# A change to a kernel

A Trainium2 kernel in Tile for eight cores. Each change is traced through the code before it is run; then its result is given, and at the end why.

## The inputs

From the reference program:

~~~python
kernel_name = 'mk_macaron_d1_jaxref_r8_a9ba8a'
_drawn_inputs = setup_float32
def setup_float32(seed: int=0):
    np.random.seed(seed)
    _w = jnp.asarray
    def _L0_attn_setup():
        import jax, jax.numpy as jnp
        import numpy as np
        NUM_HEADS = 16
        key = jax.random.key(0)
        x = jax.random.normal(key, (4, 256, 128), dtype=jnp.float32)
        return {'x': x}
    _L0_attn_in = _L0_attn_setup()
    def _L0_ffn_setup():
        import jax, jax.numpy as jnp
        import numpy as np
        D_MODEL = 128
        NUM_EXPERTS = 8
        TOP_K = 2
        B, S = (4, 256)
        key = jax.random.key(0)
        ks = jax.random.split(key, 7)
        scale_in = 1.0 / np.sqrt(D_MODEL)
        scale_hid = 1.0 / np.sqrt(2 * D_MODEL)
        return {'x': jax.random.normal(ks[0], (B, S, D_MODEL), dtype=jnp.float32), 'Wg': jax.random.normal(ks[1], (D_MODEL, NUM_EXPERTS), dtype=jnp.float32) * scale_in, 'bg': jnp.zeros((NUM_EXPERTS,), dtype=jnp.float32), 'W1': jax.random.normal(ks[2], (NUM_EXPERTS, D_MODEL, 2 * D_MODEL), dtype=jnp.float32) * scale_in, 'b1': jnp.zeros((NUM_EXPERTS, 2 * D_MODEL), dtype=jnp.float32), 'W2': jax.random.normal(ks[3], (NUM_EXPERTS, 2 * D_MODEL, D_MODEL), dtype=jnp.float32) * scale_hid, 'b2': jnp.zeros((NUM_EXPERTS, D_MODEL), dtype=jnp.float32)}
    _L0_ffn_in = _L0_ffn_setup()
    _d = {'L0_attn_x': _L0_attn_in['x'], 'L0_ffn_Wg': _L0_ffn_in['Wg'], 'L0_ffn_bg': _L0_ffn_in['bg'], 'L0_ffn_W1': _L0_ffn_in['W1'], 'L0_ffn_b1': _L0_ffn_in['b1'], 'L0_ffn_W2': _L0_ffn_in['W2'], 'L0_ffn_b2': _L0_ffn_in['b2']}
    _x0 = _d['L0_attn_x']
    _d['L0_attn_x'] = jax.random.normal(jax.random.fold_in(jax.random.key(0), 1), (16, 512, 128), dtype=_x0.dtype)
    del _x0
    return _d
def setup_float32(seed=0):
    import zlib
    import numpy as np
    out = dict(_drawn_inputs(seed))
    spreads = {'L0_ffn_bg': (0.0, 0.1), 'L0_ffn_b1': (0.0, 0.1), 'L0_ffn_b2': (0.0, 0.1)}
    factors = {}
    for name, (base, spread) in spreads.items():
        noise = np.random.default_rng([zlib.crc32(name.encode()), seed]).standard_normal(out[name].shape)
        drawn = base * np.exp(spread * noise) if base else spread * noise
        out[name] = jnp.asarray(drawn.astype(out[name].dtype))
    for name, factor in factors.items():
        out[name] = (out[name] * factor).astype(out[name].dtype)
    return out
def setup_inputs():
    return {k: jnp.asarray(v).astype(jnp.bfloat16) for k, v in setup_float32(0).items()}
~~~

## The kernel

This version passes the check below.

~~~python
import numpy as np
import ml_dtypes
import concourse.bass as bass
from concourse import mybir
BF = mybir.dt.bfloat16
F32 = mybir.dt.float32
AF = mybir.ActivationFunctionType
OP = mybir.AluOpType
AX = mybir.AxisListType
P = 128
NE = 8
NH = 16
SHIFT = 40.0
GUARD = 72.0
WARM = 30
def input_shard_spec():
    return {"L0_attn_x": (("core_a", "core_b", "hbm"), None, None)}
def _constants():
    ident = np.eye(P, dtype=np.float32)
    center = np.eye(P, dtype=np.float32)
    center[P - 1, :] = -1.0
    center[:, P - 1] = 0.0
    mean = np.full((P, P), -1.0 / 512.0, dtype=np.float32)
    last = np.zeros((P, P), dtype=np.float32)
    last[0, P - 1] = 1.0
    d = np.arange(P) % 32
    cols = np.zeros((P, 2), dtype=np.float32)
    cols[:, 0] = np.where(d < 8, GUARD / 0.5, 0.0)
    cols[:, 1] = d == 9
    return np.concatenate([ident, center, mean, last, cols], axis=1).astype(ml_dtypes.bfloat16)
def kernel(tc, ins, outs):
    nc = tc.nc
    x_in, out = ins["L0_attn_x"], outs[0]
    cst_dram = nc.inline_tensor(_constants(), name="cst")
    NCST = P * 4 + 2
    import contextlib
    with contextlib.ExitStack() as es:
        es.enter_context(tc.block(schedule_with_timeline_sim=True))
        cp = es.enter_context(tc.sbuf_pool(name="const", bufs=1))
        wk = es.enter_context(tc.sbuf_pool(name="work", bufs=2))
        sm = es.enter_context(tc.sbuf_pool(name="small", bufs=4))
        ep = es.enter_context(tc.sbuf_pool(name="e", bufs=1))
        ps_z = es.enter_context(tc.psum_pool(name="ps_z", bufs=2))
        ps_f = es.enter_context(tc.psum_pool(name="ps_f", bufs=1))
        ps_m = es.enter_context(tc.psum_pool(name="ps_m", bufs=1))
        dp = es.enter_context(tc.tile_pool(name="dram", bufs=2, space=bass.MemoryType.DRAM))
        sc_es = contextlib.ExitStack()
        ps_sc = sc_es.enter_context(tc.psum_pool(name="ps_sc", bufs=2))
        x0 = cp.tile([P, 4, P], BF, name="x0")
        nc.sync.dma_start(out=x0[:], in_=x_in[0, :, :].rearrange("(p k) d -> p k d", k=4))
        wgr = cp.tile([P, NE], BF, name="wgr")
        nc.sync.dma_start(out=wgr[:], in_=ins["L0_ffn_Wg"][:, :])
        x1in = cp.tile([P, 4, P], BF, name="x1in")
        nc.sync.dma_start(out=x1in[:], in_=x_in[1, :, :].rearrange("(p k) d -> p k d", k=4))
        bgr = cp.tile([1, NE], BF, name="bgr")
        nc.sync.dma_start(out=bgr[:], in_=ins["L0_ffn_bg"][:].rearrange("(o e) -> o e", o=1))
        cst = cp.tile([P, NCST], BF, name="cst")
        nc.scalar.dma_start(out=cst[:], in_=cst_dram[:, :])
        b1r = cp.tile([1, NE * 256], BF, name="b1r")
        nc.scalar.dma_start(out=b1r[:], in_=ins["L0_ffn_b1"][:, :].rearrange("(o e) h -> o (e h)", o=1))
        w1 = cp.tile([P, NE, 256], BF, name="w1")
        for q in range(2):
            nc.scalar.dma_start(out=w1[:, 4 * q : 4 * q + 4, :], in_=ins["L0_ffn_W1"][4 * q : 4 * q + 4, :, :].rearrange("e d h -> d e h"))
        b2 = cp.tile([P, P], BF, name="b2")
        nc.vector.memset(b2[:], 0.0)
        nc.sync.dma_start(out=b2[0:NE, :], in_=ins["L0_ffn_b2"][:, :])
        w2 = cp.tile([P, NE, 2, P], BF, name="w2")
        nc.sync.dma_start(out=w2[:], in_=ins["L0_ffn_W2"][:, :, :].rearrange("e (p c) d -> p e (c d)", c=2))
        xs_in = [x0, x1in]
        eps = cp.tile([P, 1], F32, name="eps")
        nc.vector.memset(eps[:], 1e-5)
        nshift = cp.tile([P, 1], F32, name="nshift")
        nc.vector.memset(nshift[:], -SHIFT)
        mhalf = cp.tile([P, 4, 1], F32, name="mhalf")
        nc.gpsimd.memset(mhalf[:], -0.5)
        ident = cst[:, 0:P]
        center = cst[:, P : 2 * P]
        ones = cst[:, 2 * P : 3 * P]
        lastrow = cst[0:1, 3 * P : 4 * P]
        gcols = cp.tile([P, 2], F32, name="gcols")
        nc.gpsimd.tensor_copy(gcols[:], cst[:, 4 * P : 4 * P + 2])
        hot = cp.tile([P, 1], BF, name="hot")
        nc.gpsimd.memset(hot[:], 1.0)
        ident32 = cp.tile([P, P], F32, name="ident32")
        nc.scalar.copy(ident32[:], ident)
        nc.scalar.preload_act_table_set("natural_log_exp_and_others")
        xa_s, cx_s = [], []
        for i in range(3):
            v = cp.tile([P, 4, P], F32, name=f"xa{i}")
            nc.gpsimd.memset(v[:, :, P - 1 : P], 1.0)
            xa_s.append(v)
            v = cp.tile([P, 4, P], BF, name=f"cx{i}")
            nc.gpsimd.memset(v[:], 0.0)
            cx_s.append(v)
        turn = [0]
        warm = cp.tile([P, 256], BF, name="warm")
        nc.vector.memset(warm[:], 0.0)
        def warm_up(n):
            w = ps_z.tile([P, 256], F32, tag="z", name="w")
            for _ in range(n):
                nc.tensor.matmul(w[:], lhsT=warm[:, 0:P], rhs=warm[:, 0:256], start=True, stop=True)
        def fill(n):
            w = ps_z.tile([P, 512], F32, tag="z", name="w")
            for _ in range(n):
                nc.tensor.matmul(w[:], lhsT=warm[:, 0:P], rhs=cst[:, 0:512], start=True, stop=True)
        wg = cp.tile([P, 2, NE], BF, name="wg")
        def prep_wg():
            t = ps_f.tile([P, NE], F32, tag="f", name="t")
            nc.tensor.matmul(t[:], lhsT=center, rhs=wgr[:], start=True, stop=False)
            nc.tensor.matmul(t[:], lhsT=lastrow, rhs=bgr[:], start=False, stop=True)
            nc.vector.tensor_copy(wg[:, 0, :], t[:])
            nc.vector.tensor_tensor(wg[:, 1, :], t[:], wg[:, 0, :], OP.subtract)
        w1c = cp.tile([P, NE, 2, P], BF, name="w1c")
        def prep_w1():
            for q in range(2):
                t = ps_sc.tile([P, 2, 512], F32, tag="sc", name="t")
                for i in range(2):
                    qq = 2 * q + i
                    nc.tensor.matmul(t[:, i, :], lhsT=center, rhs=w1[:, 2 * qq : 2 * qq + 2, :], start=True, stop=False)
                    nc.tensor.matmul(t[:, i, :], lhsT=lastrow, rhs=b1r[:, qq * 512 : qq * 512 + 512], start=False, stop=True)
                for i in range(2):
                    src = t[:, i, :].rearrange("q (e p c) -> q e c p", c=2, e=2)
                    dst = w1c[:, 4 * q + 2 * i : 4 * q + 2 * i + 2, :, :]
                    nc.scalar.copy(dst, src)
        xm = []
        va = cp.tile([P, 8, 4, 4, 32], BF, name="va")
        xhT = cp.tile([P, 8, 512], BF, name="xhT")
        mus = cp.tile([P, 8], F32, name="mus")
        over = cp.tile([P, 2], BF, name="over")
        def prep_attn_tiles():
            for g in range(4):
                nc.gpsimd.memset(va[:, 2 * g : 2 * g + 2], 0.0)
                nc.gpsimd.memset(va[:, 2 * g : 2 * g + 2, :, :, 8:9], 1.0)
            v = cp.tile([P, 4, 4, 512], BF, name="xm")
            for g in range(4):
                nc.gpsimd.memset(v[:, g], 0.0)
            xm.append(v)
        x1 = [cp.tile([P, 4, P], F32, name=f"x1_{b}") for b in range(2)]
        x2 = [cp.tile([P, 4, P], F32, name=f"x2_{b}") for b in range(2)]
        xo = [cp.tile([P, 4, P], BF, name=f"xo_{b}") for b in range(2)]
        def ln_stats(src, nk, pool_pow=False):
            st = sm.tile([P, nk, 6], F32, tag="st", name="st")
            mv = sm.tile([P, nk, 2], F32, tag="mv", name="mv")
            for k in range(nk):
                nc.vector.bn_stats(st[:, k, :], src[:, k, :])
            for k in range(nk):
                nc.vector.bn_aggr(mv[:, k, :], st[:, k, :])
            rs = sm.tile([P, nk, 1], F32, tag="rs", name="rs")
            if pool_pow:
                nc.gpsimd.tensor_scalar(out=rs[:], in0=mv[:, :, 1:2], scalar1=1e-5, scalar2=None, op0=OP.add)
                nc.gpsimd.tensor_tensor(rs[:], rs[:], mhalf[:, 0:nk, :], OP.pow)
            else:
                nc.scalar.activation(rs[:], mv[:, :, 1:2], AF.Ln, bias=eps[:])
                nc.scalar.activation(rs[:], rs[:], AF.Exp, scale=-0.5)
            return mv, rs
        def ffn_prep(src, tagp, busy=False, bcast=0):
            pool, tag = tagp
            nk = src.shape[1]
            N = nk * P
            mv, rs = ln_stats(src, nk, busy)
            i = turn[0] % 3
            turn[0] += 1
            xa, cx = xa_s[i], cx_s[i]
            for k in range(nk):
                nc.vector.tensor_scalar(out=xa[:, k, 0 : P - 1], in0=src[:, k, 0 : P - 1], scalar1=mv[:, k, 0:1], scalar2=rs[:, k, :], op0=OP.subtract, op1=OP.mult)
            pt = pool.tile([P, N], F32, tag=tag, name="pt")
            for k in range(nk):
                nc.tensor.transpose(pt[:, k * P : k * P + P], xa[:, k, :], ident32[:])
            xT = wk.tile([P, N], BF, tag="xT", name="xT", bufs=4)
            if busy:
                nc.vector.tensor_copy(xT[:], pt[:])
            else:
                nc.scalar.copy(xT[:], pt[:])
            xl = wk.tile([P, N], BF, tag="xl", name="xl")
            nc.vector.tensor_tensor(xl[:], pt[:], xT[:], OP.subtract)
            p = [xT]
            yield p
            lg = pool.tile([P, nk, NE], F32, tag=tag, name="lg")
            for k in range(nk):
                ks = slice(k * P, k * P + P)
                nc.tensor.matmul(lg[:, k, :], lhsT=xT[:, ks], rhs=wg[:, 0, :], start=True, stop=False)
                nc.tensor.matmul(lg[:, k, :], lhsT=xT[:, ks], rhs=wg[:, 1, :], start=False, stop=False)
                nc.tensor.matmul(lg[:, k, :], lhsT=xl[:, ks], rhs=wg[:, 0, :], start=False, stop=True)
            m8 = sm.tile([P, nk, 8], F32, tag="m8", name="m8")
            for k in range(nk):
                nc.vector.max(m8[:, k, :], lg[:, k, :])
            d = sm.tile([P, nk, NE], F32, tag="d", name="d")
            nc.vector.tensor_tensor(d[:], lg[:], m8[:, :, 0:1].to_broadcast([P, nk, NE]), OP.subtract)
            mk = sm.tile([P, nk, NE], F32, tag="mk", name="mk")
            nc.vector.tensor_tensor(mk[:], lg[:], m8[:, :, 1:2].to_broadcast([P, nk, NE]), OP.is_ge)
            ex = sm.tile([P, nk, NE], F32, tag="ex", name="ex")
            nc.scalar.activation(ex[:], d[:], AF.Exp)
            ew = sm.tile([P, nk, NE], F32, tag="ew", name="ew")
            nc.vector.tensor_tensor(ew[:], ex[:], mk[:], OP.mult)
            s = sm.tile([P, nk, 1], F32, tag="s", name="s")
            nc.vector.reduce_sum(s[:], ew[:], axis=AX.X)
            r = sm.tile([P, nk, 1], F32, tag="r", name="r")
            nc.vector.reciprocal(r[:], s[:])
            c32 = wk.tile([P, nk, NE], F32, tag="c32", name="c32", bufs=4)
            nc.vector.scalar_tensor_tensor(out=c32[:], in0=ew[:], scalar=0.5, in1=r[:].to_broadcast([P, nk, NE]), op0=OP.mult, op1=OP.mult)
            nc.vector.tensor_copy(cx[:, 0:nk, 0:NE], c32[:])
            p.extend([cx, c32])
            yield p
            ct = pool.tile([P, N], BF, tag=tag, name="ct")
            for k in range(nk):
                nc.tensor.transpose(ct[:, k * P : k * P + P], cx[:, k, :], ident)
            combT = wk.tile([P, N], BF, tag="combT", name="combT", bufs=4)
            nc.vector.tensor_copy(combT[:], ct[:])
            cb_all = None
            if bcast:
                cd = dp.tile([bcast, N], BF, tag="cd", name="cd")
                nc.gpsimd.dma_start(out=cd[:], in_=combT[NE - bcast : NE, :])
                cb_all = wk.tile([P, bcast, N], BF, tag="cball", name="cball", bufs=1)
                nc.gpsimd.dma_start(out=cb_all[:], in_=cd[:].rearrange("(o e) n -> o (e n)", o=1).to_broadcast([P, bcast * N]))
            p.extend([combT, cb_all])
            yield p
        class Ffn:
            def __init__(self, src, dst, prep, ytag, how, split=False):
                self.src, self.dst, self.prep, self.ytag, self.how = src, dst, prep, ytag, how
                self.nk = src.shape[1]
                self.split = split
                self.N = self.nk * P
                self.y = self.acc = None
                self.base = src
                self.h = {}
                self.xe = {}
            def second(self, out_t, h, e, first, last):
                for k in range(self.nk):
                    for c in range(2):
                        nc.tensor.matmul(out_t[:, k, :], lhsT=h[:, c, k * P : k * P + P], rhs=w2[:, e, c, :], start=(first and c == 0), stop=(last and c == 1), skip_group_check=True)
            def z(self, e, zt, wide, eng, cs=(0, 1)):
                N, nk, how = self.N, self.nk, self.how[e]
                if 0 in cs:
                    self.cb(e)
                    self.h[e] = wk.tile([P, 2, N], BF, tag="h", name="h", bufs=4)
                xe, h = self.xe[e], self.h[e]
                w = 2 if wide else 1
                for c0 in range(0, 2, w):
                    if c0 not in cs:
                        continue
                    z = zt[0].tile([P, w, N], F32, tag=zt[1], name="z", bufs=2)
                    for c in range(w):
                        nc.tensor.matmul(z[:, c, :], lhsT=w1c[:, e, c0 + c, :], rhs=xe[:], start=True, stop=True)
                    hs = h[:, c0 : c0 + w, :]
                    if how == "s":
                        cbs = self.prep[4][:, e - NE + self.prep[4].shape[1], :]
                        nc.vector.scalar_tensor_tensor(out=hs, in0=z[:], scalar=0.0, in1=cbs.unsqueeze(1).to_broadcast([P, w, N]), op0=OP.max, op1=OP.mult)
                    elif eng == "v":
                        nc.vector.tensor_scalar(out=hs, in0=z[:], scalar1=0.0, scalar2=None, op0=OP.max)
                    else:
                        nc.scalar.activation(hs, z[:], AF.Relu)
            def cb(self, e):
                if e in self.xe:
                    return
                N, nk, how = self.N, self.nk, self.how[e]
                xe = self.prep[0]
                if how == "p":
                    cx = self.prep[1]
                    cb = ps_z.tile([P, N], BF, tag="z", name="cb")
                    for k in range(nk):
                        nc.tensor.transpose(cb[:, k * P : k * P + P], cx[:, k, e : e + 1].to_broadcast([P, P]), ident)
                    xt = xe
                    xe = wk.tile([P, N], BF, tag="xse", name="xse", bufs=5)
                    nc.vector.tensor_tensor(xe[:], xt[:], cb[:], OP.mult)
                self.xe[e] = xe
            def s(self, e, yt=None):
                yt = yt or (ps_z, "z")
                nk, how, h = self.nk, self.how[e], self.h.pop(e)
                if how == "a":
                    first = self.acc is None
                    if first:
                        self.acc = wk.tile([P, nk, P], F32, tag="acc", name="acc")
                    ye = yt[0].tile([P, nk, P], F32, tag=yt[1], name="ye")
                    self.second(ye, h, e, True, True)
                    into, self.base = self.acc[:], self.base if first else self.acc[:]
                    for k in range(nk):
                        nc.vector.scalar_tensor_tensor(
                            out=into[:, k, :], in0=ye[:, k, :], scalar=self.prep[2][:, k, e : e + 1],
                            in1=self.base[:, k, :], op0=OP.mult, op1=OP.add)
                    self.base = into
                    return
                if how == "q":
                    ye = yt[0].tile([P, nk, P], F32, tag=yt[1], name="ye")
                    self.second(ye, h, e, True, True)
                    t = wk.tile([P, nk, P], F32, tag="tq", name="tq", bufs=2)
                    for k in range(nk):
                        nc.scalar.activation(t[:, k, :], ye[:, k, :], AF.Identity, scale=self.prep[2][:, k, e : e + 1])
                    q = wk.tile([P, nk, P], F32, tag="qa", name="qa", bufs=1)
                    nc.gpsimd.tensor_tensor(q[:], t[:], self.base, OP.add)
                    self.base = q[:]
                    return
                if self.y is None:
                    self.y = self.ytag[0].tile([P, nk, P], F32, tag=self.ytag[1], name="y")
                    combT = self.prep[3]
                    for k in range(nk):
                        nc.tensor.matmul(self.y[:, k, :], lhsT=combT[:, k * P : k * P + P], rhs=b2[:], start=(k == 0), stop=False, skip_group_check=True)
                self.second(self.y, h, e, False, e == NE - 1)
                if e == NE - 1 and self.split:
                    for k in range(self.nk):
                        nc.vector.tensor_tensor(self.dst[:, k, :], self.y[:, k, :], self.base[:, k, :], OP.add)
                elif e == NE - 1:
                    nc.vector.tensor_tensor(self.dst, self.y[:], self.base, OP.add)
        def attn_prep(b, tagp, tagq):
            pool, tag = tagp
            mv, rs = ln_stats(x1[b], 4, True)
            v = va[:, 4 * b : 4 * b + 4]
            for k in range(4):
                nc.vector.tensor_scalar(
                    out=v[:, :, k, :, 0:8], in0=x1[b][:, k, :].rearrange("p (g r d) -> p g r d", g=4, d=8),
                    scalar1=mv[:, k, 0:1], scalar2=rs[:, k, :], op0=OP.subtract, op1=OP.mult)
            sq = sm.tile([P, 4, 4, 4, 8], F32, tag="sq", name="sq", bufs=1)
            for k in range(4):
                nc.gpsimd.tensor_tensor(sq[:, :, k], v[:, :, k, :, 0:8], v[:, :, k, :, 0:8], OP.mult)
            mu = ps_z.tile([P, 4], F32, tag="z", name="mu")
            for g in range(4):
                for k in range(4):
                    nc.tensor.matmul(mu[:, g : g + 1], lhsT=v[:, g, k].rearrange("p r c -> p (r c)"), rhs=ones[:, 0:1], start=(k == 0), stop=(k == 3))
            nc.vector.tensor_copy(mus[:, 4 * b : 4 * b + 4], mu[:])
            for gg in range(2):
                yield xhT
                pt = (tagp, tagq)[gg][0].tile([P, 2, 512], BF, tag=(tagp, tagq)[gg][1], name="pt")
                for g in range(2):
                    for k in range(4):
                        nc.tensor.transpose(pt[:, g, k * P : k * P + P], v[:, 2 * gg + g, k].rearrange("p r c -> p (r c)"), ident)
                for g in range(2):
                    gi = 4 * b + 2 * gg + g
                    nc.vector.tensor_scalar(out=xhT[:, gi, :], in0=pt[:, g, :], scalar1=mus[:, gi : gi + 1], scalar2=None, op0=OP.add)
            guard(b, sq)
            guard_mean(b)
            yield xhT
        def attn_prep0():
            mv, rs = ln_stats(x1[0], 4)
            yield 0
            v = va[:, 0:4]
            sq = sm.tile([P, 4, 4, 4, 8], F32, tag="sq", name="sq", bufs=1)
            for k in range(4):
                nc.vector.tensor_scalar(
                    out=v[:, :, k, :, 0:8], in0=x1[0][:, k, :].rearrange("p (g r d) -> p g r d", g=4, d=8),
                    scalar1=mv[:, k, 0:1], scalar2=rs[:, k, :], op0=OP.subtract, op1=OP.mult)
                nc.gpsimd.tensor_tensor(sq[:, :, k], v[:, :, k, :, 0:8], v[:, :, k, :, 0:8], OP.mult)
            n2 = sm.tile([P, 68], F32, tag="n2", name="n2", bufs=2)
            n2v = n2[:, 0:64].rearrange("p (g k r) -> p g k r", g=4, k=4)
            def norms(k0, k1):
                for k in range(k0, k1):
                    nc.vector.reduce_sum(n2v[:, :, k, :], sq[:, :, k], axis=AX.X)
            mu = ps_z.tile([P, 4], F32, tag="z", name="mu")
            for g in range(4):
                for k in range(4):
                    nc.tensor.matmul(mu[:, g : g + 1], lhsT=v[:, g, k].rearrange("p r c -> p (r c)"), rhs=ones[:, 0:1], start=(k == 0), stop=(k == 3))
            norms(0, 2)
            nc.vector.tensor_copy(mus[:, 0:4], mu[:])
            nc.vector.scalar_tensor_tensor(out=n2[:, 64:68], in0=mus[:, 0:4], scalar=gcols[:, 0:1], in1=mus[:, 0:4], op0=OP.mult, op1=OP.mult)
            norms(2, 4)
            top = sm.tile([P, 1], F32, tag="top", name="top", bufs=2)
            pts = []
            for gg in range(2):
                pool, tag = ((ps_m, "m"), (ps_z, "z"))[gg]
                pt = pool.tile([P, 2, 512], BF, tag=tag, name="pt")
                for g in range(2):
                    for k in range(4):
                        nc.tensor.transpose(pt[:, g, k * P : k * P + P], v[:, 2 * gg + g, k].rearrange("p r c -> p (r c)"), ident)
                pts.append(pt)
            for g in range(4):
                nc.vector.tensor_scalar(out=xhT[:, g, :], in0=pts[g // 2][:, g % 2, :], scalar1=mus[:, g : g + 1], scalar2=None, op0=OP.add)
                if g == 0:
                    nc.vector.reduce_max(top[:], n2[:], axis=AX.X)
                    yield 1
                    nc.vector.tensor_scalar(out=over[:, 0:1], in0=top[:], scalar1=GUARD, scalar2=None, op0=OP.is_gt)
                if g == 1:
                    yield 2
            yield 3
        n2s, flag = [], []
        def guard(b, sq):
            n2 = sm.tile([P, 68], F32, tag="n2", name="n2", bufs=2)
            nc.vector.reduce_sum(n2[:, 0:64], sq[:].rearrange("p g k r d -> p (g k r) d"), axis=AX.X)
            n2s.append(n2)
        def guard_mean(b):
            n2 = n2s[0]
            mb = mus[:, 4 * b : 4 * b + 4]
            nc.vector.scalar_tensor_tensor(out=n2[:, 64:68], in0=mb, scalar=gcols[:, 0:1], in1=mb, op0=OP.mult, op1=OP.mult)
            top = sm.tile([P, 1], F32, tag="top", name="top", bufs=2)
            nc.vector.reduce_max(top[:], n2[:], axis=AX.X)
            nc.vector.tensor_scalar(out=over[:, b : b + 1], in0=top[:], scalar1=GUARD, scalar2=None, op0=OP.is_gt)
        bias0 = cp.tile([P, 1], F32, name="bias0")
        def hold(tagp):
            t = tagp[0].tile([P, 1], F32, tag=tagp[1], name="t")
            nc.tensor.matmul(t[:], lhsT=ones, rhs=over[:, 0:1], start=True, stop=True)
            nc.vector.tensor_scalar(out=bias0[:], in0=t[:], scalar1=1e30, scalar2=-SHIFT, op0=OP.mult, op1=OP.add)
        def guard_flag(tagp):
            cnt = tagp[0].tile([1, 1], F32, tag=tagp[1], name="cnt")
            for b in range(2):
                nc.tensor.matmul(cnt[:], lhsT=over[:, b : b + 1], rhs=hot[:], start=(b == 0), stop=(b == 1))
            fl = cp.tile([1, 1], mybir.dt.int32, name="fl")
            nc.vector.tensor_copy(fl[:], cnt[:])
            flag.append(fl)
        def true_max():
            rv = nc.values_load(flag[0][0:1, 0:1], min_val=0, max_val=2 * P,
                                skip_runtime_bounds_check_because="a count of partitions, only compared with zero")
            with tc.If(rv > 0, preferred_fallthrough_block=False):
                sa = ep.tile([P, 8, 4, 4, 8], F32, tag="sa", name="sa")
                xq = ep.tile([P, 512], BF, tag="xq", name="xq")
                xi = ep.tile([P, 512], BF, tag="xi", name="xi")
                vi = ep.tile([P, 4, 4, 32], BF, tag="vi", name="vi")
                mi = sm.tile([P, 1], F32, tag="mi", name="mi", bufs=1)
                ex = ep.tile([P, 4, 512], BF, tag="sex", name="ex")
                po = ep.tile([P, 512], F32, tag="po", name="po")
                ai = sm.tile([P, 4, 4, 8], F32, tag="ai", name="ai", bufs=1)
                mx = sm.tile([P, 4, 4], F32, tag="mx", name="mx", bufs=1)
                rd = sm.tile([P, 4, 4, 1], F32, tag="srd", name="srd", bufs=1)
                with tc.For_i(0, 8, 1) as i:
                    nc.vector.tensor_copy(vi[:], va[:, bass.ds(i, 1)].squeeze(1))
                    nc.vector.tensor_copy(xi[:], xhT[:, bass.ds(i, 1), :].squeeze(1))
                    nc.vector.tensor_copy(mi[:], mus[:, bass.ds(i, 1)])
                    for r in range(4):
                        rows = slice(32 * r, 32 * r + 32)
                        for I in range(0, 4, 2):
                            sc = ps_sc.tile([P, 2, 512], F32, tag="sc", name="sc")
                            for j in range(2):
                                nc.tensor.matmul(sc[:, j, :], lhsT=xi[rows, (I + j) * P : (I + j) * P + P], rhs=xi[rows, :], start=True, stop=True)
                            nc.vector.reduce_max(mx[:, I : I + 2, r], sc[:], axis=AX.X)
                    nc.vector.tensor_scalar(out=vi[:, :, :, 9], in0=mx[:], scalar1=-1.0, scalar2=None, op0=OP.mult)
                    nc.vector.tensor_scalar(out=xi[:], in0=xi[:], scalar1=gcols[:, 1:2], scalar2=None, op0=OP.add)
                    pt = ps_m.tile([P, 512], BF, tag="m", name="pt")
                    for k in range(4):
                        nc.tensor.transpose(pt[:, k * P : k * P + P], vi[:, k].rearrange("p r c -> p (r c)"), ident)
                    nc.vector.tensor_scalar(out=xq[:], in0=pt[:], scalar1=mi[:], scalar2=None, op0=OP.add)
                    pv = ps_z.tile([P, 512], F32, tag="z", name="pv")
                    for r in range(4):
                        rows = slice(32 * r, 32 * r + 32)
                        for J in range(0, 4, 2):
                            sc = ps_sc.tile([P, 2, 512], F32, tag="sc", name="sc")
                            for j in range(2):
                                nc.tensor.matmul(sc[:, j, :], lhsT=xi[rows, (J + j) * P : (J + j) * P + P], rhs=xq[rows, :], start=True, stop=True)
                            nc.scalar.activation(ex[:, J : J + 2, :], sc[:], AF.Exp)
                        for j in range(4):
                            nc.tensor.matmul(pv[rows, :], lhsT=vi[:, j, r, :], rhs=ex[:, j, :], start=(j == 0), stop=(j == 3), skip_group_check=True)
                    nc.vector.tensor_copy(po[:], pv[:])
                    pt = ps_m.tile([P, 4, 4, 32], F32, tag="m", name="pt")
                    for k in range(4):
                        nc.tensor.transpose(pt[:, k].rearrange("p r c -> p (r c)"), po[:, k * P : k * P + P], ident32[:])
                    nc.vector.reciprocal(rd[:], pt[:, :, :, 8:9])
                    nc.vector.tensor_tensor(ai[:], pt[:, :, :, 0:8], rd[:].to_broadcast([P, 4, 4, 8]), OP.mult)
                    nc.vector.tensor_copy(sa[:, bass.ds(i, 1)].squeeze(1), ai[:])
                for b in range(2):
                    for k in range(4):
                        dst = x1[b][:, k, :].rearrange("p (g r d) -> p g r d", g=4, d=8)
                        nc.vector.tensor_tensor(dst, sa[:, 4 * b : 4 * b + 4, k], dst, OP.add)
                nc.vector.tensor_copy(x2[0][:, 3, :], x1[0][:, 3, :])
                nc.vector.memset(va[:, :, :, :, 0:8], 0.0)
                nc.vector.memset(xhT[:], 0.0)
        def mask(b, k0, k1):
            for r in range(4):
                rows = slice(32 * r, 32 * r + 32)
                nc.gpsimd.tensor_copy(xm[0][rows, :, r, k0 * P : k1 * P], xhT[rows, 4 * b : 4 * b + 4, k0 * P : k1 * P])
        def score(sc_ap, b, h, J, n0, n1, full):
            g, r = h // 4, 32 * (h % 4)
            xh = xhT[:, 4 * b : 4 * b + 4]
            if full:
                nc.tensor.matmul(sc_ap, lhsT=xm[0][:, g, h % 4, J * P : J * P + P], rhs=xh[:, g, n0 * P : n1 * P], start=True, stop=True)
            else:
                nc.tensor.matmul(sc_ap, lhsT=xh[r : r + 32, g, J * P : J * P + P], rhs=xh[r : r + 32, g, n0 * P : n1 * P], start=True, stop=True)
        def attn(b, res, rt):
            a3 = ep.tile([P, 4, 4, 4, P], BF, tag="a3", name="a3", bufs=2)
            a20 = [ep.tile([P, 4, 4, P], BF, tag=f"a20_{g}", name="a20") for g in range(4)]
            a1 = ep.tile([P, 4, 2, 4, P], BF, tag="a1", name="a1")
            t3 = ep.tile([P, 4, 3, 4, P], BF, tag="t3", name="t3")
            t2 = ep.tile([P, 4, 2, 4, P], BF, tag="t2", name="t2")
            t1 = ep.tile([P, 4, 1, 4, P], BF, tag="t1", name="t1")
            bias = bias0 if b == 0 else nshift
            def blk(J, I, h):
                g, r = h // 4, h % 4
                u, v = 2 * (g // 2) + r // 2, 2 * (r % 2) + g % 2
                if J == 3:
                    return a3[:, g, I, r, :]
                if J == 2 and I <= 2:
                    return a20[g][:, I, r, :]
                if J == 0 and I == 0:
                    return a20[g][:, 3, r, :]
                if J == 1 and I <= 1:
                    return a1[:, u, I, v, :]
                if I == 3:
                    return t3[:, g, J, r, :]
                if I == 2:
                    return t2[:, g, J, r, :]
                return t1[:, u, 0, v, :]
            res.append(blk)
            for u in range(NH // 2):
                sc = ps_sc.tile([P, 2, 4, P], F32, tag="sc", name="sc")
                for q in range(2):
                    score(sc[:, q, :, :], b, 2 * u + q, 3, 0, 4, u >= rt)
                if b == 0 and u == 0:
                    hold(Z)
                g, r = u // 2, 2 * (u % 2)
                nc.scalar.activation(a3[:, g, :, r : r + 2, :].rearrange("p i h c -> p h i c"), sc[:], AF.Exp, bias=bias[:])
                if u % 2 == 1:
                    nc.sync.dma_start_transpose(out=t3[:, g].rearrange("p i h c -> p (i h) c"), in_=a3[:, g, 0:3].rearrange("p i h c -> p (i h c)"))
                yield u
            for u in range(NH // 2):
                sc = ps_sc.tile([P, 2, 4, P], F32, tag="sc", name="sc")
                for q in range(2):
                    score(sc[:, q, 0:3, :], b, 2 * u + q, 2, 0, 3, True)
                    score(sc[:, q, 3, :], b, 2 * u + q, 0, 0, 1, True)
                g, r = u // 2, 2 * (u % 2)
                nc.scalar.activation(a20[g][:, :, r : r + 2, :].rearrange("p i h c -> p h i c"), sc[:], AF.Exp, bias=bias[:])
                if u % 2 == 1:
                    nc.sync.dma_start_transpose(out=t2[:, g].rearrange("p i h c -> p (i h) c"), in_=a20[g][:, 0:2].rearrange("p i h c -> p (i h c)"))
                yield u
            for u in range(NH // 4):
                sc = ps_sc.tile([P, 4, 2, P], F32, tag="sc", name="sc")
                hb = (u // 2) * 8 + (u % 2) * 2
                for gg in range(2):
                    for q in range(2):
                        score(sc[:, 2 * q + gg, :, :], b, hb + 4 * gg + q, 1, 0, 2, True)
                nc.scalar.activation(a1[:, u].rearrange("p i h c -> p h i c"), sc[:], AF.Exp, bias=bias[:])
                nc.sync.dma_start_transpose(out=t1[:, u].rearrange("p i h c -> p (i h) c"), in_=a1[:, u, 0].rearrange("p h c -> p (h c)"))
                yield u
        def attn_pv(b, blk, I, tagp):
            pv = tagp[0].tile([P, NH, 16], F32, tag=tagp[1], name="pv")
            for q in range(4):
                for h in range(4 * q, 4 * q + 4):
                    for j in range(4):
                        nc.tensor.matmul(pv[:, h, 0:9], lhsT=blk(j, I, h), rhs=va[:, 4 * b + h // 4, j, h % 4, 0:9], start=(j == 0), stop=(j == 3))
                if q < 3:
                    yield q
            rd = sm.tile([P, NH, 1], F32, tag="rd", name="rd")
            if b == 0:
                nc.vector.tensor_scalar(out=rd[:], in0=pv[:, :, 8:9], scalar1=1e-30, scalar2=None, op0=OP.max)
                nc.vector.reciprocal(rd[:], rd[:])
            else:
                nc.vector.reciprocal(rd[:], pv[:, :, 8:9])
            at = sm.tile([P, NH, 8], F32, tag="at", name="at")
            nc.vector.tensor_tensor(at[:], pv[:, :, 0:8], rd[:].to_broadcast([P, NH, 8]), OP.mult)
            nc.vector.tensor_tensor(x2[b][:, I, :], at[:].rearrange("p h d -> p (h d)"), x1[b][:, I, :], OP.add)
            yield 3
        def gather(every, b, k0, k1):
            n = (k1 - k0) * P
            src = xo[b][:, k0:k1, :].rearrange("p k d -> p (k d)")
            dst = every[:, :, b, k0 * P : k1 * P]
            with tc.collective(replica_groups=[list(range(8))], shared_outs=[dst], sems=1) as cc:
                (recv,) = cc.sems
                inc = cc.remote_dma_broadcast_einops(dst, src, remote_sem=recv, repeat="R p f -> S p R f")
                cc.wait_inc(recv, inc, acquire=[dst])
            nc.sync.dma_start(out=out[:, :, :].rearrange("(r b) (p k) d -> p b r k d", b=2, k=4)[:, b, :, k0:k1, :], in_=dst)
        F, M, Z, SC = (ps_f, "f"), (ps_m, "m"), (ps_z, "z"), (ps_sc, "sc")
        hp = tc.high_priority
        def run(g, n=99):
            r = None
            for _ in range(n):
                v = next(g, None)
                if v is None:
                    return r
                r = v
            return r
        def hrun(g, n=99):
            with hp():
                return run(g, n)
        p0, p1 = ffn_prep(xs_in[0][:], M), ffn_prep(xs_in[1][:], F, bcast=3)
        f = Ffn(xs_in[0][:], x1[0][:], run(p0, 1), M, "aapppppp", split=True)
        prep_wg()
        prep_w1()
        warm_up(WARM)
        blks = []
        with tc.manual_schedule(engines={mybir.EngineType.PE}):
            hrun(p0, 1)
            f.z(0, SC, False, "a")
            f.z(1, SC, True, "a")
            f1 = Ffn(xs_in[1][:], x1[1][:], run(p1, 1), F, "pppppsss")
            with hp():
                f.cb(2)
                f.cb(3)
            f.s(0, M)
            f.s(1, SC)
            f.z(2, SC, True, "a")
            hrun(p0, 1)
            run(p1, 1)
            f.cb(4)
            for e in range(3, NE):
                f.z(e, SC, True, "a")
                f.s(e - 1)
                if e + 2 < NE:
                    f.cb(e + 2)
                if e == 5:
                    run(p1, 1)
                if e == 6:
                    f1.cb(0)
            f1.cb(1)
            f1.cb(2)
            f.s(7)
            prep_attn_tiles()
        with tc.manual_schedule(engines={mybir.EngineType.PE, mybir.EngineType.Activation, mybir.EngineType.DVE}):
            f1.z(0, SC, True, "a")
            f1.z(1, SC, True, "a")
            pa = attn_prep0()
            run(pa, 1)
            f1.cb(3)
            f1.s(0)
            f1.z(2, SC, True, "a")
            f1.cb(4)
            f1.s(1)
            f1.z(3, SC, True, "a")
            run(pa, 1)
            f1.z(4, SC, True, "a")
            at = attn(0, blks, 4)
            run(pa, 1)
            run(at, 1)
            run(pa)
            f1.s(2)
            mask(0, 3, 4)
            mask(0, 0, 3)
        with tc.manual_schedule(engines={mybir.EngineType.PE}):
            pa = attn_prep(1, F, M)
            for u in range(20):
                if u > 0:
                    run(at, 1)
                if u in (2, 4, 6):
                    f1.z(4 + u // 2, Z, False, "v")
                if u in (1, 3, 5, 7, 8):
                    f1.s({1: 3, 3: 4, 5: 5, 7: 6, 8: 7}[u])
                if u == 9:
                    fill(1)
                if 14 <= u < 17:
                    hrun(pa, 1)
                if u == 10:
                    pv3 = attn_pv(0, blks[0], 3, M)
                if 10 <= u < 14:
                    hrun(pv3, 1)
                if u == 17:
                    pv2 = attn_pv(0, blks[0], 2, F)
                if u >= 17:
                    hrun(pv2, 1)
                if u == 18:
                    guard_flag(Z)
            fill(2)
        true_max()
        with tc.manual_schedule(engines={mybir.EngineType.PE}):
            mask(1, 3, 4)
            mask(1, 0, 3)
            at = attn(1, blks, 2)
            pv0, pv1, pv3 = attn_pv(0, blks[0], 0, F), attn_pv(0, blks[0], 1, F), None
            for u in range(20):
                run(at, 1)
                if u == 0:
                    fill(4)
                if u == 1:
                    hrun(pv2, 1)
                if 2 <= u < 6:
                    hrun(pv0, 1)
                if u in (7, 9, 11, 12):
                    hrun(pv1, 1)
                if u == 7:
                    pc = ffn_prep(x2[0][:, 2:4, :], M, busy=True)
                    fc = Ffn(x2[0][:, 2:4, :], xo[0][:, 2:4, :], hrun(pc, 1), M, "aaaaaaap")
                if u == 8:
                    fc.z(0, Z, True, "v")
                if u == 9:
                    hrun(pc, 1)
                    fc.z(1, Z, True, "v")
                if u == 11:
                    fc.s(0, M)
                if u == 12:
                    fc.cb(2)
                if u == 13:
                    fc.s(1, M)
                    fc.z(2, Z, True, "v")
                if u == 14:
                    hrun(pc, 1)
                    fc.cb(3)
                    pv3 = attn_pv(1, blks[1], 3, F)
                if u in (14, 16, 18):
                    hrun(pv3, 1)
                if u in (15, 17, 19):
                    e = (u - 11) // 2
                    fc.s(e)
                    fc.z(e + 1, Z, True, "v")
                    fc.cb(e + 2)
                if u == 18:
                    pd = ffn_prep(x2[0][:, 0:2, :], Z, busy=True)
                    fd = Ffn(x2[0][:, 0:2, :], xo[0][:, 0:2, :], hrun(pd, 1), None, "aaaaaaap")
            sc_es.close()
            ps_t = es.enter_context(tc.psum_pool(name="ps_t", bufs=1))
            A, B, ZZ = (ps_t, "pa"), (ps_t, "pb"), (ps_t, "zz")
            fd.ytag = A
            pa = ffn_prep(x2[1][:, 2:4, :], B)
            pb = ffn_prep(x2[1][:, 0:2, :], A)
            pvs = [pv3, None] + [g for I in (2, 0, 1) for g in [attn_pv(1, blks[1], I, F)] * 4 + [None] * 2]
            seq = [(fc, 5), (fc, 6), (fc, 7)] + [(fd, e) for e in range(NE)]
            i = 0
            while i < len(seq):
                for _ in range(2):
                    g = pvs.pop(0) if pvs else None
                    if g:
                        hrun(g, 1)
                if i == 0 or i == 4:
                    hrun(pd, 1)
                if i == 6:
                    fa = Ffn(x2[1][:, 2:4, :], xo[1][:, 2:4, :], hrun(pa, 1), B, "aaaaaaap")
                    seq += [(fa, e) for e in range(NE)]
                if i == 7 or i == 11:
                    hrun(pa, 1)
                if i == 13:
                    fb = Ffn(x2[1][:, 0:2, :], xo[1][:, 0:2, :], hrun(pb, 1), A, "aaaaaaap")
                    seq += [(fb, e) for e in range(NE)]
                if i == 14 or i == 18:
                    hrun(pb, 1)
                g, e = seq[i]
                if i + 2 < len(seq):
                    seq[i + 2][0].cb(seq[i + 2][1])
                if i + 1 < len(seq):
                    seq[i + 1][0].z(seq[i + 1][1], ZZ, True, "a")
                g.s(e)
                i += 1
        every = ep.tile([P, 8, 2, 512], BF, tag="a3", name="every", bufs=2)
        gather(every, 0, 0, 4)
        gather(every, 1, 2, 4)
        gather(every, 1, 0, 2)
~~~

## The check

Each version is built for the chip and then run in the instruction-level simulator with its race detector on. The run must end, and the outputs must be finite and agree with the reference within bounds. A version can fail by a data race, a semaphore race, a deadlock, NaN or inf, wrong values, a read of memory that it has not written, or a refusal by the build. The simulator fills memory that was never written with NaN and refuses most reads of bytes that still belong to an earlier tile. Tile gives a tile its slot at its first write; tiles of one tag take their slots in the order in which the code first writes them, while other ready work may be reordered; a deadlock over slots is found when the kernel is built.

## Change 1, to the kernel above

~~~diff
--- before.py
+++ after.py
@@ -675,7 +675,7 @@
                     fc.cb(e + 2)
                 if u == 18:
                     pd = ffn_prep(x2[0][:, 0:2, :], Z, busy=True)
-                    fd = Ffn(x2[0][:, 0:2, :], xo[0][:, 0:2, :], hrun(pd, 1), None, "aaaaaaap")
+                    fd = Ffn(x2[0][:, 0:2, :], xo[0][:, 0:2, :], hrun(pd, 1), None, "qqaaaaap")
             sc_es.close()
             ps_t = es.enter_context(tc.psum_pool(name="ps_t", bufs=1))
             A, B, ZZ = (ps_t, "pa"), (ps_t, "pb"), (ps_t, "zz")
@@ -693,12 +693,12 @@
                 if i == 0 or i == 4:
                     hrun(pd, 1)
                 if i == 6:
-                    fa = Ffn(x2[1][:, 2:4, :], xo[1][:, 2:4, :], hrun(pa, 1), B, "aaaaaaap")
+                    fa = Ffn(x2[1][:, 2:4, :], xo[1][:, 2:4, :], hrun(pa, 1), B, "qqaaaaap")
                     seq += [(fa, e) for e in range(NE)]
                 if i == 7 or i == 11:
                     hrun(pa, 1)
                 if i == 13:
-                    fb = Ffn(x2[1][:, 0:2, :], xo[1][:, 0:2, :], hrun(pb, 1), A, "aaaaaaap")
+                    fb = Ffn(x2[1][:, 0:2, :], xo[1][:, 0:2, :], hrun(pb, 1), A, "qqaaaaap")
                     seq += [(fb, e) for e in range(NE)]
                 if i == 14 or i == 18:
                     hrun(pb, 1)
~~~

### Trace

1. Hunks.
   - Hunk 1: `fd`'s `how` string goes from "aaaaaaap" to "qqaaaaap". Experts 0 and 1 of `fd` leave the `"a"` branch of `s` for the `"q"` branch: tags "tq" (bufs=2) and "qa" (bufs=1) in pool `wk`, ScalarE and GpSimd instructions, and `self.base`.
   - Hunk 2: the same string for `fa`.
   - Hunk 3: the same string for `fb`.

2. Does `z` or `cb` change for "q"? `cb` tests only `how == "p"`, so `xe` stays `self.prep[0]`. `z` tests only `how == "s"`, and `eng` "a" (or "v") gives a plain Relu. `h` is therefore unweighted, and the weight comes later from `scale=self.prep[2][:, k, e : e + 1]`, the `c32` tile, as in "a". No difference in value here.

3. Is `prep[2]` there in time? `hrun(pd, 1)` at i == 0 runs the second part, which does `p.extend([cx, c32])`. `fd.s(0)` comes at i == 3. For `fa`, i == 7 precedes i == 11; for `fb`, i == 14 precedes i == 19. All three are in time.

4. Operand legality. `ye` is PSUM fp32 [P, 2, 128], 1024 B, one bank. `nc.scalar.activation(t[:, k, :], ye[:, k, :], AF.Identity, scale=...)` reads PSUM on ScalarE with a [P,1] fp32 pointer scale. The GpSimd add `nc.gpsimd.tensor_tensor(q[:], t[:], self.base, OP.add)` has `t`, `q` and `x2[...]` all in SBUF, so the rule that GpSimd cannot touch PSUM is kept. Shapes are all [P, 2, 128]. Identity is a cheap function, and the Trainium skill says such fillers appear in every table set.

5. Space. "tq" adds 2 × 1024 B and "qa" 1024 B, 3072 B in total; neither tag existed in the earlier version, where no string holds a q. Sums per partition, padded to 32 B:
   - const: 73376.
   - work: xT 4096, xl 2048, c32 512, combT 4096, cball 3072, h 8192, xse 5120, acc 4096, plus 3072 new, giving 34304.
   - small: 9120.
   - e: a3 32768, a20 16384, a1 8192, t3 12288, t2 8192, t1 4096, sa 4096, xq/xi/vi 3072, sex 4096, po 2048, giving 95232.
   - Total 212032 against about 212,800. It fits with about 800 B, thinly.

6. First trip, `fd.s(0)`. `base` is `x2[0][:, 0:2, :]`. `t`#0 takes a "tq" slot. `q`#0 is first written by the GpSimd add and takes the only "qa" slot. Then `self.base = q[:]`.

7. Second trip, `fd.s(1)`. `t`#1 takes the other "tq" slot. `q = wk.tile([P, nk, P], F32, tag="qa", name="qa", bufs=1)` creates `q`#1, and the next line adds `t`#1 to `self.base`, now `q`#0[:], into `q`#1. Can `q`#1 get a slot? Its slot is assigned at this add, its first write. The one slot is held by `q`#0 until every accessor of `q`#0 is done. This same add is an accessor of `q`#0, as its second input. So the add needs the release of `q`#0, and that release depends on the add. A cycle of one instruction.

8. Does anything break the cycle? The tile is a new one, not the old one written in place, unlike `self.acc`, which is made once and passed as `into`. No second buffer exists: `bufs=1` is on the call. No reordering helps, since the dependence is inside one instruction. Nothing closes it.

9. The hand-over to "a" at e == 2: `first` is true, `self.acc` is created, `self.base if first` gives `q`[:], and the scalar_tensor_tensor writes the "acc" tile. This would be correct in value, and "acc" has two buffers. At e == 7 the final add takes `self.base`, by then `acc`. No fault, but it is never reached.

10. `fa` and `fb` repeat the pair: their second "q" has the same self-dependence. Their first one only waits for the previous FFN's `q`, last read by that FFN's e == 2 add, issued earlier; that alone would be harmless.

11. Weighing: space fits by the sum, though narrowly, so a refusal for space is the lesser possibility. The circular wait on "qa" in `fd.s(1)` is certain on every schedule, and slot deadlocks are found at build. The forecast is a deadlock.

Verdict before the run: it deadlocks (chance of passing: 3 in 100).

### Result

The version deadlocked.

~~~text
concourse.bass_interp.DeadlockException: Deadlock detected!
Tile qa_1968 (needed by I-1969, InstTensorTensor from kernel.py::289) is waiting for a slot of tag 'qa' (without tag= or offset=, a tile's tag is its name) of pool 'work' (bufs=1); all of that tag's slots are held by qa_1915.
Tile ye_2113 (needed by I-2114, InstMatmult from kernel.py::230) is waiting for a slot of tag 'z' of pool 'ps_z' (bufs=2); all of that tag's slots are held by ye_2013, ye_2043.
If the tiles on a line above must be live at the same time, raise bufs= for their tag or give some of them another tag.
Core 0, ins I-2018, InstTensorScalarPtr from kernel.py::277 deadlocked waiting for instruction I-1969, InstTensorTensor from kernel.py::289 to complete in instruction I-2018
Core 0, ins I-2019, InstTensorScalarPtr from kernel.py::277 deadlocked waiting for instruction I-1969, InstTensorTensor from kernel.py::289 to complete in instruction I-2019
Core 0, ins I-2019, InstTensorScalarPtr from kernel.py::277 deadlocked waiting for instruction I-2018, InstTensorScalarPtr from kernel.py::277 to start in instruction I-2019
Core 0, ins I-2048, InstTensorScalarPtr from kernel.py::277 deadlocked waiting for instruction I-2018, InstTensorScalarPtr from kernel.py::277 to complete in instruction I-2048
Core 0, ins I-2115, InstMatmult from kernel.py::230 deadlocked waiting for instruction I-2114, InstMatmult from kernel.py::230 to start in instruction I-2115
Core 0, ins I-2116, InstMatmult from kernel.py::230 deadlocked waiting for instruction I-2115, InstMatmult from kernel.py::230 to start in instruction I-2116
Core 0, ins I-2117, InstMatmult from kernels/tile
~~~

## Trying a fix

Step 7 found it: I-1969, the GpSimd add, needs qa_1968 while reading qa_1915, which holds the only slot. I-2018, ye_2013, ye_2043 and ye_2113 wait behind it. A repair can separate the new sum's slot from the old's; "tq" already has two, so the add can write `t` in place.

~~~diff
--- before.py
+++ after.py
@@ -286,7 +286,6 @@
                     for k in range(nk):
                         nc.scalar.activation(t[:, k, :], ye[:, k, :], AF.Identity, scale=self.prep[2][:, k, e : e + 1])
-                    q = wk.tile([P, nk, P], F32, tag="qa", name="qa", bufs=1)
-                    nc.gpsimd.tensor_tensor(q[:], t[:], self.base, OP.add)
-                    self.base = q[:]
+                    nc.gpsimd.tensor_tensor(t[:], t[:], self.base, OP.add)
+                    self.base = t[:]
                     return
                 if self.y is None:
~~~

The first sum stays in one "tq" slot, the second product takes the other, and the add reads both and writes the second in place. It needs no third slot. The next FFN reuses slots whose readers are earlier. Dropping "qa" lowers the space total by 1024 B. The `z` queue then drains through ScalarE as it did through VectorE. A second fault hidden behind the first is the remaining, small risk. Chance of passing: 92 in 100.

The patched version passed the check.

The pass confirms that the in-place add removes the circular wait and keeps both "q" experts in `fd`, `fa` and `fb`; it was not run on a chip. Only the separate `q` tile goes. No other place needs mending, since all three share the branch. Two wordings need correction. "ye_2013, ye_2043 and ye_2113 wait": the first two hold the "z" slots. "Drains through ScalarE" is true of experts 0 and 1 only.

## Why change 1 failed

The deciding rule is Tile's: a tile gets its slot at its first write, and a slot is released only after every accessor of its tile. One instruction therefore cannot first-write a tile in the only slot of a tag while it reads the tile that holds that slot. The kernel before the change had no "q" expert, and its "a" path makes `self.acc` once and adds in place.

On a chip. The build stops while the instructions are being ordered, so no program exists and nothing reaches a chip.

The trace in hindsight. The forecast was right, by the right cause. Steps 7 and 8 decided it.

One false step: step 1 lists "Hunk 3"; the diff has two hunks, and `fa` and `fb` both stand in the second. The byte sums of step 5 recount to 212032 against about 212,800. The patched version drops "qa" and comes to 211008, so its pass does not test the larger sum.

The patched version keeps "qq" in all three FFNs. Its pass bears out the values of steps 2 and 9, with the hand-over to `self.acc` now reached. The self-dependence that step 10 sees in `fa` and `fb` follows from the shared branch; the message does not show it separately.

To carry over. When a change makes a branch run twice in a chain, check whether its new tile is computed from the previous tile of the same tag: with `bufs=1` the instruction that first writes the new tile then waits for a slot that only its own read can release.
